# A change to a kernel

A Trainium2 kernel in Tile. Each change is traced through the code before it is run; then its result is given, and at the end why.

## The inputs

From the reference program:

~~~python
kernel_name = 'mk_recurrent_d1_jaxref_r4_cfdb0b'
_drawn_inputs = setup_inputs
def setup_inputs(seed: int=0):
    np.random.seed(seed)
    _w = jnp.asarray
    def _L0_attn_setup():
        import jax, jax.numpy as jnp
        import numpy as np
        B, T, D, H = (4, 512, 256, 16)
        HD = D // H
        def l2_norm(x, eps=1e-12):
            return x / jnp.maximum(jnp.linalg.norm(x, axis=-1, keepdims=True), eps)
        key = jax.random.key(seed)
        ks = jax.random.split(key, 11)
        std = 0.02
        w = lambda k, shape: jax.random.normal(k, shape, jnp.float32) * std
        return dict(x=jax.random.normal(ks[0], (B, T, D), jnp.float32), Wq=w(ks[1], (D, D)), Wk=w(ks[2], (D, D)), Wv=w(ks[3], (D, D)), Wgamma=w(ks[4], (D, H)), Wf1=w(ks[5], (D, HD)), Wf2=w(ks[6], (HD, D)), Wog1=w(ks[7], (D, HD)), Wog2=w(ks[8], (HD, D)), norm_w=jnp.ones((D,), jnp.float32), Wo=w(ks[9], (D, D)))
    _L0_attn_in = _L0_attn_setup()
    def _L0_ffn_setup():
        import jax, jax.numpy as jnp
        import numpy as np
        B, S, D = (2, 512, 256)
        E, K, DFF = (8, 2, 4 * 256)
        EPS_GATE = 1e-08
        EPS_LN = 1e-05
        key = jax.random.key(seed)
        ks = jax.random.split(key, 4)
        scaled = lambda k, shape, fan: jax.random.normal(k, shape, jnp.float32) / np.sqrt(fan).astype(np.float32)
        return {'x': jax.random.normal(ks[0], (B, S, D), jnp.float32), 'Wg': scaled(ks[1], (D, E), D), 'bg': jnp.zeros((E,), jnp.float32), 'W1': scaled(ks[2], (E, D, DFF), D), 'b1': jnp.zeros((E, DFF), jnp.float32), 'W2': scaled(ks[3], (E, DFF, D), DFF), 'b2': jnp.zeros((E, D), jnp.float32), 'gamma': jnp.ones((D,), jnp.float32), 'beta': jnp.zeros((D,), jnp.float32)}
    _L0_ffn_in = _L0_ffn_setup()
    _d = {'L0_attn_x': _L0_attn_in['x'], 'L0_attn_Wq': _L0_attn_in['Wq'], 'L0_attn_Wk': _L0_attn_in['Wk'], 'L0_attn_Wv': _L0_attn_in['Wv'], 'L0_attn_Wgamma': _L0_attn_in['Wgamma'], 'L0_attn_Wf1': _L0_attn_in['Wf1'], 'L0_attn_Wf2': _L0_attn_in['Wf2'], 'L0_attn_Wog1': _L0_attn_in['Wog1'], 'L0_attn_Wog2': _L0_attn_in['Wog2'], 'L0_attn_norm_w': _L0_attn_in['norm_w'], 'L0_attn_Wo': _L0_attn_in['Wo'], 'L0_ffn_Wg': _L0_ffn_in['Wg'], 'L0_ffn_bg': _L0_ffn_in['bg'], 'L0_ffn_W1': _L0_ffn_in['W1'], 'L0_ffn_b1': _L0_ffn_in['b1'], 'L0_ffn_W2': _L0_ffn_in['W2'], 'L0_ffn_b2': _L0_ffn_in['b2'], 'L0_ffn_gamma': _L0_ffn_in['gamma'], 'L0_ffn_beta': _L0_ffn_in['beta']}
    _x0 = _d['L0_attn_x']
    _d['L0_attn_x'] = jax.random.normal(jax.random.fold_in(jax.random.key(seed), 1), (8, 512, 256), dtype=_x0.dtype)
    del _x0
    return _d
def setup_inputs(seed=0):
    import zlib
    import numpy as np
    out = dict(_drawn_inputs(seed))
    spreads = {'L0_attn_norm_w': (1.0, 0.2),
     'L0_ffn_bg': (0.0, 0.1),
     'L0_ffn_b1': (0.0, 0.365),
     'L0_ffn_b2': (0.0, 0.1),
     'L0_ffn_gamma': (1.0, 0.2),
     'L0_ffn_beta': (0.0, 0.404)}
    factors = {'L0_attn_Wgamma': 8.0,
     'L0_attn_Wf1': 8.0,
     'L0_attn_Wf2': 8.0,
     'L0_attn_Wog1': 8.0,
     'L0_attn_Wog2': 8.0}
    for name, (base, spread) in spreads.items():
        noise = np.random.default_rng([zlib.crc32(name.encode()), seed]).standard_normal(out[name].shape)
        drawn = base * np.exp(spread * noise) if base else spread * noise
        out[name] = jnp.asarray(drawn.astype(out[name].dtype))
    for name, factor in factors.items():
        out[name] = (out[name] * factor).astype(out[name].dtype)
    return out
~~~

## The kernel

This version passes the check below. Parts that the changes do not touch are left out, as marked.

~~~python
from contextlib import ExitStack
from itertools import zip_longest
import concourse.bass as bass
import concourse.tile as tile
from concourse import mybir
from concourse.masks import make_identity
from concourse._compat import with_exitstack
F32 = mybir.dt.float32
I32 = mybir.dt.int32
AF = mybir.ActivationFunctionType
ALU = mybir.AluOpType
AX = mybir.AxisListType
PSUM = bass.MemoryType.PSUM
DRAM = bass.MemoryType.DRAM
P = 128
NB = 64
CS = [16, 16, 16, 16, 16, 16, 16, 16]
GC = 2
HB = 4
EARLY = 50.0
LEAD = 10.0
SLACK = 6
PART = 0.85
TS = 256
# ... lines 25 to 48 left out
):
    nc = tc.nc
    B, T, D = x.shape
    H = Wgamma.shape[1]
    HD = D // H
    E, _, DFF = W1.shape
    KD = D // P
    NF = DFF // P
    NTB = T // NB
    NP = B * NB // P
    NT = NTB * NP
    HP = P // HD
    SB = HB * HD
    NSB = P // SB
    NX = 2 * NT * P // TS + E - 1
    assert B * H == P and KD == 2 and 2 * NB == P and B * NB == 512 and NP == 4
    assert len(CS) == NTB and NSB <= 4 and 2 * SB <= P
    const = ctx.enter_context(tc.tile_pool(name="const", bufs=1))
    dram = ctx.enter_context(tc.tile_pool(name="dram", bufs=1, space=DRAM))
    ps_c = ctx.enter_context(tc.tile_pool(name="ps_c", bufs=1, space=PSUM))
    ps_p = ctx.enter_context(tc.tile_pool(name="ps_p", bufs=4, space=PSUM))
    def bank(name):
        return ps_p.tile([P, 512], F32, tag="ps", name=name)
    ident = const.tile([P, P], F32, name="ident")
    make_identity(nc, ident)
    eps = const.tile([P, 1], F32, name="eps")
    nc.gpsimd.memset(eps, 1e-5)
    ones = const.tile([P, P], F32, name="ones")
    nc.gpsimd.memset(ones, 1.0)
    upper = const.tile([P, P], F32, name="upper")
    nc.gpsimd.affine_select(
        upper, ones, pattern=[[1, P]], base=0, channel_multiplier=-1,
        compare_op=ALU.is_gt, fill=0.0,
    )
    heads = const.tile([P, HB], F32, name="heads")
    nc.vector.tensor_reduce(
        heads,
        ident.rearrange("p (s h k) -> p h s k", h=HB, k=HD),
        AX.XY,
        ALU.add,
    )
    DX = D + 16
    xs_dram = dram.tile([NX * TS, DX], F32, name="xs_dram")
    y_dram = dram.tile([NT * P + P, D], F32, name="y_dram")
    kqd_d, g_d, og_d, f1_d, v_d, fq_d, pc_d, kt_d, ro_d, o_d, att_d = ([] for _ in range(11))
    for s, C in enumerate(CS):
        for to, shape, name in (
            (kqd_d, [3, P, HD, NB], "kqd"),
            (g_d, [P, NB], "g"),
# ... lines 98 to 106 left out
        ):
            to.append(dram.tile(shape, F32, name=f"{name}_{s}"))
    share = const.tile([P, 2, NT], F32, name="share")
    slot = const.tile([P, 2, NT], I32, name="slot")
    free = const.tile([P, NX * TS // P - 2 * NT], I32, name="free")
    owner = const.tile([P, NX], I32, name="owner")
    bias = const.tile([P, NX, NF], F32, name="bias")
    wo_sb = const.tile([P, KD, D], F32, name="wo_sb")
    wog2_sb = const.tile([HD, D], F32, name="wog2_sb")
    gam_sb = const.tile([P, D], F32, name="gam_sb")
    bet_sb = const.tile([P, D], F32, name="bet_sb")
    bg_sb = const.tile([P, E], F32, name="bg_sb")
    sp = ctx.enter_context(tc.tile_pool(name="inner", bufs=2))
    vz = []
    for i in range(2):
        t = sp.tile([P, GC, 2 * D], F32, name=f"vz{i}", bufs=1)
        nc.gpsimd.memset(t, 0.0)
        vz.append(t)
    PC = ps_c.tile([P, 4, 4, P], F32, name="PC")
    nc.vector.memset(PC, 0.0)
    def rows_of(ap, s, bb):
        return ap.rearrange("(c bb) t d -> bb t c d", bb=2)[bb, s * NB : (s + 1) * NB]
    prologue = ctx.enter_context(ExitStack())
    tokens = prologue.enter_context(tc.tile_pool(name="tokens", bufs=1, side="right"))
    rows = tokens.tile([P, NT, DX], F32, name="rows")
    xn = rows[:, :, :D]
    nc.gpsimd.memset(rows[:, :, D:], 0.0)
    nc.gpsimd.iota(rows[:, :, D].bitcast(I32), [[P, NT]], base=0, channel_multiplier=1)
    b1T = tokens.tile([P, E * NF], F32, name="b1T")
    projecting = ExitStack()
    setup = projecting.enter_context(tc.tile_pool(name="setup", bufs=2, side="right"))
    def load_weight(name, w, n):
        t = setup.tile([P, KD, n], F32, name=name, bufs=1)
        nc.sync.dma_start(t, w.rearrange("(j p) n -> p j n", p=P))
        return t
    def load_tokens(s):
        for bb, queue in enumerate((nc.gpsimd if s % 2 else nc.sync, nc.scalar)):
            queue.dma_start(
                xn[bb * NB : (bb + 1) * NB, s * NP : (s + 1) * NP], rows_of(x, s, bb)
            )
    def norm(s):
        xt = xn[:, s * NP : (s + 1) * NP]
        mv = setup.tile([P, NP, 2], F32, name="mv")
        for n in range(NP):
            st = setup.tile([P, 6], F32, name="st", bufs=4)
            nc.vector.bn_stats(st, xt[:, n])
            nc.vector.bn_aggr(mv[:, n], st)
        rstd = setup.tile([P, NP], F32, name="rstd")
        nc.scalar.activation(rstd, mv[:, :, 1], AF.Sqrt, bias=eps)
        nc.vector.reciprocal(rstd, rstd)
        for n in range(NP):
            nc.vector.tensor_scalar(
                xt[:, n], xt[:, n], mv[:, n, 0:1], rstd[:, n : n + 1],
                ALU.subtract, ALU.mult,
            )
    FG = 96 + E
    wfg_sb = setup.tile([P, KD, FG], F32, name="wfg_sb", bufs=1)
    nc.gpsimd.memset(wfg_sb, 0.0)
    load_tokens(0)
    for lo, n, w in ((0, HD, Wf1), (32, H, Wgamma), (64, HD, Wog1), (96, E, Wg)):
        nc.sync.dma_start(
            wfg_sb[:, :, lo : lo + n], w.rearrange("(j p) n -> p j n", p=P)
        )
    for s in range(1, NTB):
        load_tokens(s)
    wf2_sb = setup.tile([HD, D], F32, name="wf2_sb", bufs=1)
# ... lines 173 to 177 left out
    b1r = setup.tile([E * NF, P], F32, name="b1r", bufs=1)
    nc.sync.dma_start(b1r, b1.rearrange("e (f p) -> (e f) p", p=P))
    gating = ExitStack()
    gp = gating.enter_context(tc.tile_pool(name="gate", bufs=1))
    b2_sb = gp.tile([P, 4, D], F32, name="b2_sb")
    nc.gpsimd.memset(b2_sb, 0.0)
    for q in range(4):
        for n in range(4):
            lo = 32 * q + E * n
            nc.gpsimd.dma_start(b2_sb[lo : lo + E, n], b2)
    zero = const.tile([P, DX], F32, name="zero")
    nc.gpsimd.memset(zero, 0.0)
    nc.gpsimd.iota(
        zero[:, D : D + 1].bitcast(I32), [[1, 1]], base=NT * P, channel_multiplier=1
    )
    pg = bank("pg")
    def transposed(s):
        xT = setup.tile([P, KD, B * NB], F32, name="xT")
        for j in range(KD):
            pt = bank("pt")
            for n in range(NP):
                nc.tensor.transpose(
                    pt[:, n * P : (n + 1) * P], xn[:, s * NP + n, j * P : (j + 1) * P], ident
                )
            nc.scalar.copy(xT[:, j], pt)
        return xT
    def project_by(w, xT, lo, hi):
        pp = bank("pp")
        for j in range(KD):
            nc.tensor.matmul(
                pp[: hi - lo], w[:, j, lo:hi], xT[:, j], start=(j == 0), stop=(j == KD - 1)
            )
        return pp
    def narrow(s, xT):
        pfg = project_by(wfg_sb, xT, 0, FG)
        gs = setup.tile([FG, B * NB], F32, name="gs", bufs=2)
        nc.scalar.copy(gs, pfg[:FG])
        for n in range(NP):
            nc.tensor.transpose(
                pg[:, (s * NP + n) * E : (s * NP + n + 1) * E],
                gs[96:FG, n * P : (n + 1) * P],
                ident[96:FG, 96:FG],
            )
        for lo, to in ((0, f1_d), (64, og_d)):
            nc.scalar.dma_start(to[s], gs[lo : lo + HD])
        nc.scalar.dma_start(
            g_d[s].rearrange("(b h) t -> h b t", h=H),
            gs[32 : 32 + H].rearrange("p (b t) -> p b t", b=B),
        )
    def project(s, xT):
        def stage():
            return setup.tile([P, B * NB], F32, tag="stage", name="st_p", bufs=3)
        def spread(dst, piece, src):
            rows = dst.rearrange("(b h) k t -> h k b t", h=H)[piece * HP : (piece + 1) * HP]
            nc.sync.dma_start(
                rows.rearrange("h k b t -> (h k) b t"), src.rearrange("p (b t) -> p b t", b=B)
            )
        f1 = setup.tile([HD, B * NB], F32, tag="gs", name="f1", bufs=2)
# ... lines 236 to 277 left out
    def route(gp, wide, hot1, hot2, both):
        shape = [P, NT, E]
        sums = [both]
        step = 1
        while step < NT:
            t = gp.tile(shape, F32, tag="sums", name="sums", bufs=2)
# ... lines 284 to 290 left out
        before = gp.tile(shape, F32, name="before")
        nc.vector.tensor_tensor(before, upto, both, ALU.subtract)
        pr = ps_p.tile([P, 512], F32, tag="ps", name="pr")
# ... lines 294 to 296 left out
        pn = ps_p.tile([P, 512], F32, tag="ps", name="pn")
        nc.tensor.matmul(pn[:, :E], ones, upto[:, NT - 1], start=True, stop=True)
        full = gp.tile([P, E], F32, name="full")
        whole = gp.tile([P, E], I32, name="whole")
        nc.vector.tensor_scalar_add(full, pn[:, :E], float(TS - 1))
        nc.vector.tensor_copy(whole, full)
        bits = TS.bit_length() - 1
# ... lines 304 to 308 left out
        step = 1
        while step < E:
            t = gp.tile([P, E], F32, tag="end", name="end", bufs=2)
# ... lines 312 to 315 left out
        base = gp.tile([P, E], F32, name="base")
        nc.vector.tensor_tensor(base, end, full, ALU.subtract)
        row = gp.tile(shape, F32, name="row")
# ... lines 319 to 324 left out
        rowf = gp.tile([P, 2, NT], F32, name="rowf")
        for i, hot in enumerate((hot1, hot2)):
            at = gp.tile(shape, F32, tag="sums", name="at", bufs=2)
            nc.vector.tensor_tensor(at, hot, row, ALU.mult)
            nc.vector.tensor_reduce(rowf[:, i], at, AX.X, ALU.add)
        nc.vector.tensor_copy(slot, rowf)
        count = gp.tile([P, E], F32, name="count")
        nc.vector.tensor_copy(count, pn[:, :E])
        spare = gp.tile([P, E], F32, name="spare")
        nc.vector.tensor_tensor(spare, full, count, ALU.subtract)
        left = spare
        step = 1
        while step < E:
            t = gp.tile([P, E], F32, tag="left", name="left", bufs=2)
            nc.vector.tensor_copy(t[:, :step], left[:, :step])
            nc.vector.tensor_tensor(t[:, step:], left[:, step:], left[:, : E - step], ALU.add)
            left = t
            step *= 2
        nc.vector.tensor_tensor(left, left, spare, ALU.subtract)
        NFREE = free.shape[1]
        nth = gp.tile([P, NFREE], I32, name="nth")
        nc.gpsimd.iota(nth, [[P, NFREE]], base=0, channel_multiplier=1)
        nthf = gp.tile([P, NFREE], F32, name="nthf")
        nc.vector.tensor_copy(nthf, nth)
        shape = [P, NFREE, E]
        skip = gp.tile(shape, F32, name="skip")
        nc.vector.tensor_tensor(
            skip,
            nthf.unsqueeze(2).to_broadcast(shape),
            left.unsqueeze(1).to_broadcast(shape),
            ALU.is_ge,
        )
        nc.vector.tensor_tensor(
            skip, skip, count.unsqueeze(1).to_broadcast(shape), ALU.mult
        )
        skipped = gp.tile([P, NFREE], F32, name="skipped")
        nc.vector.tensor_reduce(skipped, skip, AX.X, ALU.add)
        nc.vector.tensor_tensor(nthf, nthf, skipped, ALU.add)
        nc.vector.tensor_copy(free, nthf)
        first = gp.tile([P, NX], I32, name="first")
        nc.gpsimd.iota(first, [[TS, NX]], base=0, channel_multiplier=0)
        firstf = gp.tile([P, NX], F32, name="firstf")
        nc.vector.tensor_copy(firstf, first)
        tiles = [P, NX, E]
        past = gp.tile(tiles, F32, name="past")
# ... lines 370 to 375 left out
        which = gp.tile([P, NX], F32, name="which")
# ... lines 377 to 379 left out
        number = gp.tile([P, E], I32, name="number")
        nc.gpsimd.iota(number, [[1, E]], base=0, channel_multiplier=0)
        numberf = gp.tile([P, E], F32, name="numberf")
        nc.vector.tensor_copy(numberf, number)
        nc.vector.tensor_tensor(
            past,
            which.unsqueeze(2).to_broadcast(tiles),
            numberf.unsqueeze(1).to_broadcast(tiles),
            ALU.is_equal,
        )
        pick = [P, NX, NF, E]
        picked = gp.tile(pick, F32, name="picked")
        nc.vector.tensor_tensor(
            picked,
            past.unsqueeze(2).to_broadcast(pick),
            b1T.rearrange("p (e f) -> p f e", e=E).unsqueeze(1).to_broadcast(pick),
            ALU.mult,
        )
        nc.vector.tensor_reduce(bias, picked, AX.X, ALU.add)
    def start_sums(gp, cw):
        nb = P // E
        cwT = gp.tile([P, NT // nb, P], F32, name="cwT")
        pc = bank("pc").rearrange("p (m t) -> p m t", t=P)
        for m in range(NT // nb):
            nc.tensor.transpose(
                pc[:, m], cw[:, m * nb : (m + 1) * nb].rearrange("p n e -> p (n e)"), ident
            )
        nc.vector.tensor_copy(cwT, pc[:, : NT // nb])
        for m in range(NT // nb):
            for q in range(4):
                at = slice(32 * q, 32 * q + 32)
                for k in range(0, 4, 2):
                    pb2 = bank("pb2")
                    nc.tensor.matmul(
                        pb2, cwT[at, m], b2_sb[at, k : k + 2].rearrange("p n d -> p (n d)"),
                        start=True, stop=True,
                    )
                    st = setup.tile([P, B * NB], F32, tag="stage", name="st_b", bufs=3)
                    nc.vector.tensor_copy(st, pb2)
                    n = m * nb + 4 * q + k
                    nc.sync.dma_start(
                        y_dram[n * P : (n + 2) * P].rearrange("(n p) d -> p n d", p=P),
                        st.rearrange("p (n d) -> p n d", n=2),
                    )
    def gate(gp, pg):
        if True:
            shape = [P, NT, E]
            def wide(t):
                return t.unsqueeze(2).to_broadcast(shape)
            rank = gp.tile([P, E], F32, name="rank")
            for e in range(E):
                nc.gpsimd.memset(rank[:, e : e + 1], float(E - e))
            lg = gp.tile(shape, F32, name="lg")
            nc.vector.tensor_tensor(
                lg,
                pg[:, : NT * E].rearrange("p (n e) -> p n e", e=E),
                bg_sb.unsqueeze(1).to_broadcast(shape),
                ALU.add,
            )
            m = gp.tile([P, NT], F32, name="m")
            nc.vector.tensor_reduce(m, lg, AX.X, ALU.max)
            nc.vector.tensor_tensor(lg, lg, wide(m), ALU.subtract)
            w = gp.tile(shape, F32, name="w")
            nc.scalar.activation(w, lg, AF.Exp)
            tot = gp.tile([P, NT], F32, name="tot")
            nc.vector.tensor_reduce(tot, w, AX.X, ALU.add)
            nc.vector.reciprocal(tot, tot)
            nc.vector.tensor_tensor(w, w, wide(tot), ALU.mult)
            def first_of_largest(v, name):
                top = gp.tile([P, NT], F32, name=f"top{name}")
                nc.vector.tensor_reduce(top, v, AX.X, ALU.max)
                hot = gp.tile(shape, F32, name=f"hot{name}")
                nc.vector.tensor_tensor(hot, v, wide(top), ALU.is_equal)
                nc.vector.tensor_tensor(
                    hot, hot, rank.unsqueeze(1).to_broadcast(shape), ALU.mult
                )
                first = gp.tile([P, NT], F32, name=f"first{name}")
                nc.vector.tensor_reduce(first, hot, AX.X, ALU.max)
                nc.vector.tensor_tensor(hot, hot, wide(first), ALU.is_equal)
                return top, hot
            top1, hot1 = first_of_largest(w, "1")
            rest = gp.tile(shape, F32, name="rest")
            nc.vector.scalar_tensor_tensor(rest, hot1, -2.0, w, ALU.mult, ALU.add)
            top2, hot2 = first_of_largest(rest, "2")
            cw = gp.tile(shape, F32, name="cw")
            nc.vector.tensor_tensor(cw, hot1, hot2, ALU.add)
            den = gp.tile([P, NT], F32, name="den")
            nc.vector.tensor_tensor(den, top1, top2, ALU.add)
            nc.vector.tensor_scalar_add(den, den, 1e-8)
            nc.vector.reciprocal(den, den)
            nc.vector.tensor_tensor(share[:, 0], top1, den, ALU.mult)
            nc.vector.tensor_tensor(share[:, 1], top2, den, ALU.mult)
            nc.vector.tensor_copy(rows[:, :, D + 1], share[:, 0])
            route(gp, wide, hot1, hot2, cw)
            nc.vector.tensor_tensor(hot1, hot1, wide(share[:, 0]), ALU.mult)
            nc.vector.tensor_tensor(hot2, hot2, wide(share[:, 1]), ALU.mult)
            nc.vector.tensor_tensor(hot1, hot1, hot2, ALU.add)
            start_sums(gp, hot1)
    def scatter():
        moves = [(slot[:, 0, n : n + 1], rows[:, n]) for n in range(NT)]
        moves += [(free[:, n : n + 1], zero) for n in range(free.shape[1])]
        moves += [(slot[:, 1, n : n + 1], rows[:, n]) for n in range(NT)]
        for m, (to, what) in enumerate(moves):
            if m == len(moves) - NT:
                nc.gpsimd.tensor_copy(rows[:, :, D + 1], share[:, 1])
            ins = nc.gpsimd.indirect_dma_start(
                out=xs_dram[:, :],
                out_offset=bass.IndirectOffsetOnAxis(ap=to, axis=0),
                in_=what,
                in_offset=None,
            )
            tc.declare_no_dep(ins.ins, group="scatter", reason="no two have the same row")
            tc.add_to_no_dep_group("scatter", ins.ins)
    def behind(ins, first):
        tc.add_manual_dep(
            ins.ins,
            first.ins.name,
            mybir.DependencyInfo(mybir.DependencyClass.NoSync, mybir.DependencyReason.DATA),
            reason="the transfer that it waits for has that long",
        )
    def op(size):
        return 0.08 + size / 960
    made, now = {}, {}
    def fetch(s):
        raw = sp.tile([P, 3, HD, NB], F32, tag="raw", name="raw", bufs=1)
        nc.sync.dma_start(
            raw.rearrange("p n k t -> p n (k t)"), kqd_d[s].rearrange("n p k t -> p n (k t)")
        )
        g = sp.tile([P, NB], F32, name="g")
        nc.sync.dma_start(g, g_d[s])
        made[s] = raw, g
    def turn_keys(s):
        raw, g = made[s]
        X = sp.tile([P, 3, NB, HD], F32, name="X", bufs=1)
        for m in (0, 2, 1):
            nc.scalar.copy(X[:, m], raw[:, m].rearrange("p k t -> p t k"))
        sq = scratch([NB, HD], "scratch_q", NB * HD)
        nc.scalar.activation(sq, X[:, 0], AF.Square)
        nc.scalar.activation(g, g, AF.Sigmoid)
        made[s] = X, g, sq
    def scratch(shape, tag, room):
        t = sp.tile([P, room], F32, tag=tag, name=tag, bufs=1)
        size = 1
        for m in shape:
            size *= m
        axes = "abcd"[: len(shape)]
        return t[:, :size].rearrange(
            f"p ({' '.join(axes)}) -> p {' '.join(axes)}", **dict(zip(axes, shape))
        )
    def paired(one, other):
        for a, b in zip_longest(one, other, fillvalue=None):
            cost = 0.0
            for f in (a, b):
                if f is not None:
                    f()
                    cost += f.cost
            yield cost
    class Do:
        def __init__(self, cost, f, *args):
            self.cost, self.f, self.args = cost, f, args
        def __call__(self):
            self.f(*self.args)
    def fine(s):
        C = CS[s]
        n = NB // C
        W = C + HD
        X, g, sq = made[s]
        k, d = X[:, 0], X[:, 2]
        rn = sp.tile([P, NB], F32, name="rn")
# ... lines 549 to 553 left out
        dec = sp.tile([P, n, C, HD], F32, name="dec", bufs=1)
        nc.vector.tensor_copy(dec[:, :, 0], dc[:, :, 0])
        nc.vector.reciprocal(rn, rn)
        Z = sp.tile([P, n, C, W], F32, name="Z", bufs=3)
# ... lines 558 to 563 left out
        fq = sp.tile([P, HD, n, 2, C], F32, tag="raw", name="fq", bufs=1)
        A = sp.tile([P, n, C, C], F32, name="A", bufs=1)
        FA = sp.tile([P, 2 * B, n, 2 * C], F32, name="FA")
        PcF = sp.tile([P, 2 * B, n], F32, name="PcF")
        pcs = sp.tile([P, HD, n], F32, name="pcs")
        step = X.rearrange("p n (c i) k -> p n i c k", i=C)
        def product(m, i, upto, tag):
            pr = scratch([n, upto, HD], tag, NB * HD)
            nc.vector.tensor_tensor(
                pr,
                Z[:, :, :upto, C:],
                step[:, m, i].unsqueeze(2).to_broadcast([P, n, upto, HD]),
                ALU.mult,
            )
            return pr
        sums = []
        def reduce_one():
            if sums:
                to, pr = sums.pop(0)
                now["work"] = nc.vector.tensor_reduce(to, pr, AX.X, ALU.add)
# ... lines 584 to 613 left out
    def hand_over(s, l):
        C = CS[s]
# ... lines 616 to 630 left out
    def solve(s, lo, hi, tag):
        C = CS[s]
        n = hi - lo
        W = C + HD
        Z, A = (t[:, lo:hi] for t in made[s][2:4])
        kept = {}
        def product(l, w):
            pr = kept[l] = scratch([n, l, w], tag, NB * HD)
            nc.vector.tensor_tensor(
                pr,
                Z[:, :, l, l:].unsqueeze(2).to_broadcast([P, n, l, w]),
                A[:, :, l, :l].unsqueeze(3).to_broadcast([P, n, l, w]),
                ALU.mult,
            )
        def add(l):
            now["work"] = nc.vector.tensor_tensor(Z[:, :, :l, l:], Z[:, :, :l, l:], kept.pop(l), ALU.add)
            if lo == 0:
                hand_over(s, l)
            if l == 1 and hi == NB // C:
                nc.sync.dma_start(
                    kt_d[s].rearrange("t p k -> p t k"),
                    made[s][2].rearrange("p c j w -> p (c j) w")[:, :, C:],
                )
                solved.append(s)
# ... lines 655 to 659 left out
    def fine_cost(s):
        C = CS[s]
        n = NB // C
        return (
            8 * op(NB * HD)
            + C * op(n * HD)
            + sum(5 * op(n * (i + 1) * HD) for i in range(C))
            + sum(2 * op(n * l * (C + HD - l)) for l in range(1, C))
        )
# ... lines 669 to 671 left out
    def open_chain(pool):
        cp.append(pool)
        for s, c in groups[:2]:
            load_values(s, c)
    def begin_chain():
        S = cp[0].tile([P, 4, 4, SB], F32, name="S")
        nc.vector.memset(S, 0.0)
        now["S"] = S
    def load_values(s, c):
        C = CS[s]
        VZ = vz[groups.index((s, c)) % 2]
        for q in range(4):
            nc.sync.dma_start(
                VZ[32 * q : 32 * q + C],
                v_d[s][q, c * C : (c + GC) * C].rearrange("(c i) b d -> i c (b d)", i=C),
            )
        now["values", s, c] = VZ
    def load_keys(s, c):
        C = CS[s]
        KT = cp[0].tile([P, 2 * D], F32, name="KT")
        for q in range(4):
            nc.sync.dma_start(
                KT[32 * q : 32 * q + C],
                kt_d[s][c * C : (c + 1) * C, 32 * q : 32 * q + 32].rearrange("i p k -> i (p k)"),
            )
        now["keys", s, c] = KT
# ... lines 698 to 700 left out
    def by_state(s, c):
        C = CS[s]
        FA, PcF = made[s][:2]
        S = now["S"]
# ... lines 705 to 715 left out
        if not last(s, c):
            dec = cp[0].tile([P, 4, 4, SB], F32, name="sdec", bufs=1)
# ... lines 718 to 723 left out
    def store_chunks():
        for store in pending:
            store()
        pending.clear()
    def last(s, c):
        return s == NTB - 1 and c == NB // CS[s] - 1
    def add_v(s, c):
        C = CS[s]
        if c % 2 == 0:
            now["RO"] = cp[0].tile([P, 2, 2 * D], F32, name="RO")
        RO = now["RO"]
        ro = RO[:, c % 2]
        shape = "p (m b v) -> p m b v"
# ... lines 737 to 743 left out
        def store():
            if 2 * C == 32:
                nc.gpsimd.dma_start(
                    ro_d[s].rearrange("q r c d -> (q r) c d")[:, c - 1 : c + 1], RO
                )
                return
            for q in range(4):
                nc.gpsimd.dma_start(
                    ro_d[s][q, :, c - 1 : c + 1], RO[32 * q : 32 * q + 2 * C]
                )
# ... lines 754 to 759 left out
    def by_keys(s, c):
        C = CS[s]
# ... lines 762 to 773 left out
    def renew():
        S = cp[0].tile([P, 4, 4, SB], F32, name="S")
# ... lines 776 to 786 left out
    def parts(s):
        n = NB // CS[s]
        if s < NTB - 2:
            return [(0, n)]
        if s == NTB - 2:
            return [(0, n // 2), (n // 2, n)]
        return [(0, n // 2), (n // 2, n * 3 // 4), (n * 3 // 4, n)]
    def load_output(s, lo, hi):
        C = CS[s]
        if lo == 0:
            now["R", s] = cp[0].tile([P, C, NB // C, HD], F32, name="R", bufs=1)
        R = now["R", s]
# ... lines 799 to 808 left out
    def output(s, lo, hi, tag):
        C = CS[s]
        n = hi - lo
        Z = made[s][2][:, lo:hi]
        R = now["R", s][:, :, lo:hi]
        if lo == 0:
            now["O", s] = cp[0].tile([P, NB // C, C, HD], F32, name="O", bufs=1)
        O = now["O", s][:, lo:hi]
        kept = {}
        def product(j):
            shape = [P, n, C - j, HD]
            pr = kept[j] = scratch([n, C - j, HD], tag, NB * HD) if j else O
            nc.vector.tensor_tensor(
                pr,
                Z[:, :, j, j:C].unsqueeze(3).to_broadcast(shape),
                R[:, j].unsqueeze(2).to_broadcast(shape),
                ALU.mult,
            )
        def add(j):
            o = O[:, :, j:]
            now["work"] = nc.vector.tensor_tensor(o, o, kept.pop(j), ALU.add)
        def store():
            at = slice(lo * C, hi * C)
            nc.sync.dma_start(
                o_d[s][at].rearrange("t b (h v) -> (b h) t v", v=HD),
                O.rearrange("p c i v -> p (c i) v"),
            )
            if hi == NB // C:
                written.append(s)
# ... lines 838 to 843 left out
    def output_cost(s):
        C = CS[s]
        return sum(2 * op(NB // C * i * HD) for i in range(1, C)) + op(NB * HD)
    written, loaded, attended, gated = [], [], [], {}
    LATE = (NTB - 2, NTB - 1)
    WAIT = "nothing to do yet"
    def experts(mp):
        def load_weights(t):
            e = nc.sync.value_load(owner[0:1, t : t + 1], min_val=0, max_val=E - 1)
            w1 = mp.tile([P, KD, DFF], F32, name="w1")
            nc.sync.dma_start(w1, W1[bass.ds(e, 1)].rearrange("o (j p) f -> p (o j) f", p=P))
            w2 = mp.tile([P, NF, D], F32, name="w2")
            nc.sync.dma_start(w2, W2[bass.ds(e, 1)].rearrange("o (f p) d -> p (o f) d", p=P))
            return w1, w2
        def load_rows(t):
            xs = mp.tile([P, TS // P, DX], F32, name="xs", bufs=4)
            nc.sync.dma_start(
                xs, xs_dram[t * TS : (t + 1) * TS].rearrange("(n p) d -> p n d", p=P)
            )
            return xs
        def turn(xs):
            pt = bank("pt").rearrange("p (j t) -> p j t", j=KD)
            for j in range(KD):
                for n in range(TS // P):
                    nc.tensor.transpose(
                        pt[:, j, n * P : (n + 1) * P], xs[:, n, j * P : (j + 1) * P], ident
                    )
            xT = mp.tile([P, KD, TS], F32, name="xT_s")
            nc.scalar.copy(xT, pt)
            return xT
        def add_to_sums(xs, n, y):
            nc.gpsimd.indirect_dma_start(
                out=y_dram[:, :],
                out_offset=bass.IndirectOffsetOnAxis(
                    ap=xs[:, n, D : D + 1].bitcast(I32), axis=0
                ),
                in_=y,
                in_offset=None,
                compute_op=ALU.add,
            )
        now_xs, nxt = load_rows(0), load_rows(1)
        w1, w2 = load_weights(0)
        xT = turn(now_xs)
        yield 0.9
        for t in range(NX):
            xs = now_xs
            hs = []
            for f in range(0, NF, 2):
                ph = bank("ph").rearrange("p (k t) -> p k t", k=2)
                h = mp.tile([P, 2, TS], F32, name="h", bufs=6)
                hs.append(h)
# ... lines 895 to 914 left out
            for n in range(TS // P):
# ... lines 916 to 924 left out
                y = mp.tile([P, D], F32, name="y", bufs=4)
                nc.scalar.activation(y, py, AF.Identity, scale=xs[:, n, D + 1 : D + 2])
                add_to_sums(xs, n, y)
# ... lines 928 to 933 left out
    def moments(pool, t, i, mv):
        st = pool.tile([P, 6], F32, name="st_f", bufs=4)
        nc.vector.bn_stats(st, t)
        nc.vector.bn_aggr(mv[:, i], st)
    def deviation(pool, mv):
        r = pool.tile([P, 2, NP], F32, name="r", bufs=4)
        nc.scalar.activation(r[:, 0], mv[:, :, 1], AF.Sqrt, bias=eps)
        yield 0.5
        nc.vector.reciprocal(r[:, 0], r[:, 0])
        nc.vector.scalar_tensor_tensor(r[:, 1], mv[:, :, 0], -1.0, r[:, 0], ALU.mult, ALU.mult)
        return r
    def normed(t, i, r):
        nc.scalar.activation(
            t, t, AF.Identity, bias=r[:, 1, i : i + 1], scale=r[:, 0, i : i + 1]
        )
    def attend(s):
        pool = cp[0]
        o = pool.tile([P, NP, D], F32, name="o_f", bufs=1)
        t = pool.tile([P, NP, D], F32, tag="t_f", name="by_state", bufs=1)
        for bb in range(2):
# ... lines 954 to 960 left out
        og1 = pool.tile([HD, B * NB], F32, name="og1", bufs=1)
# ... lines 962 to 966 left out
        sg = pool.tile([P, NP, D], F32, tag="t_f", name="sg", bufs=1)
# ... lines 968 to 977 left out
        mv = pool.tile([P, NP, 2], F32, name="mv_f", bufs=1)
# ... lines 979 to 985 left out
        zT = pool.tile([P, NP, KD, P], F32, tag="t_f", name="zT", bufs=1)
# ... lines 987 to 1020 left out
    def fetch_sums(fp, s):
        g = fp.tile([P, NP, D], F32, name="g", bufs=NTB)
        nc.sync.dma_start(
            g,
            y_dram[s * NP * P : (s + 1) * NP * P].rearrange("(n p) d -> p n d", p=P),
        )
        return g
    def finish(fp, s, g):
        mv = fp.tile([P, NP, 2], F32, name="mv_g", bufs=4)
# ... lines 1030 to 1036 left out
        wide = [P, NP, D]
# ... lines 1038 to 1045 left out
        while s not in attended:
            yield WAIT
        att = fp.tile([P, NP, D], F32, name="att_f", bufs=3)
# ... lines 1049 to 1052 left out
        for bb in range(2):
            nc.gpsimd.dma_start(
                rows_of(out, s, bb), g[bb * NB : (bb + 1) * NB], accum_op=ALU.add
            )
    gate(gp, pg)
    gating.close()
    scatter()
# ... lines 1060 to 1063 left out
    nw_sb = setup.tile([P, KD], F32, name="nw_sb", bufs=1)
# ... lines 1065 to 1068 left out
    class Work:
        def __init__(self, lanes):
            self.lanes = lanes
            self.queue = []
            self.credit = 0.0
            self.turn = 0
        def spend(self, share):
            self.credit += share
            waiting = 0
            while self.queue and self.credit > 0 and waiting < self.lanes:
                self.turn = (self.turn + 1) % min(self.lanes, len(self.queue))
                cost = next(self.queue[self.turn], None)
# ... lines 1081 to 1084 left out
                else:
                    self.credit -= cost
                    waiting = 0
            if not self.queue or waiting:
                self.credit = 0.0
    def both(share, other):
        for _ in range(8):
            inner.spend(share / 8)
            between.spend(share / 16)
            beside.spend(other / 8)
    late = ExitStack()
    def everything_else():
# ... lines 1097 to 1106 left out
        with tc.tile_pool(name="moe", bufs=2, side="right") as mp:
            yield from experts(mp)
        fp = late.enter_context(tc.tile_pool(name="fin", bufs=2, side="right"))
# ... lines 1110 to 1115 left out
    def with_output(s):
        n = NB // CS[s]
        if s < 2:
            return paired(
                solve(s, 0, n // 2, "scratch_a"), solve(s, n // 2, n, "scratch_o")
            )
        return paired(
            solve(s, 0, n, "scratch_a"), output(s - 2, 0, NB // CS[s - 2], "scratch_o")
        )
    def attention():
        for s in range(NTB):
            while s not in written:
                yield WAIT
            yield from attend(s)
# ... lines 1130 to 1136 left out
        while (s, 0) not in loaded:
# ... lines 1138 to 1142 left out
        while (s, 0) not in loaded:
# ... lines 1144 to 1150 left out
    def stretch(s):
        C = CS[s]
        n = NB // C
        while s not in solved:
# ... lines 1155 to 1186 left out
    open_chain(ctx.enter_context(tc.tile_pool(name="chain", bufs=2)))
# ... lines 1188 to 1190 left out
    while 0 not in solved:
# ... lines 1192 to 1207 left out
_INS = [
# ... lines 1209 to 1212 left out
_OUTS = [((8, 512, 256), 'float32')]
def kernel(**inputs):
# ... lines 1215 to 1221 left out
    for name in _INS:
        a = _np.ascontiguousarray(inputs[name])
        arrays[f"in_{name}_dram"] = a
        args.append(nc.dram_tensor(f"in_{name}_dram", a.shape, _mybir.dt.from_np(a.dtype), kind="ExternalInput").ap())
    for i, (shape, dtype) in enumerate(_OUTS):
        dt = _mybir.dt.from_np(_np.dtype(dtype))
        args.append(nc.dram_tensor(f"out_{i}_dram", shape, dt, kind="ExternalOutput").ap())
# ... lines 1229 to 1234 left out
~~~

## The check

Each version is built for the chip and then run in the instruction-level simulator with its race detector on. The run must end, and the outputs must be finite and agree with the reference within bounds. A version can fail by a data race, a semaphore race, a deadlock, NaN or inf, wrong values, a read of memory that it has not written, or a refusal by the build. The simulator fills memory that was never written with NaN and refuses most reads of bytes that still belong to an earlier tile. Tile gives a tile its slot at its first write; tiles of one tag take their slots in the order in which the code first writes them, while other ready work may be reordered; a deadlock over slots is found when the kernel is built.

## Change 1, to the kernel above

~~~diff
--- before.py
+++ after.py
@@ -87,8 +87,7 @@
         AX.XY,
         ALU.add,
     )
-    DX = D + 16
-    xs_dram = dram.tile([NX * TS, DX], F32, name="xs_dram")
+    xn_dram = dram.tile([NT * P, D], F32, name="xn_dram")
     y_dram = dram.tile([NT * P + P, D], F32, name="y_dram")
     kqd_d, g_d, og_d, f1_d, v_d, fq_d, pc_d, kt_d, ro_d, o_d, att_d = ([] for _ in range(11))
     for s, C in enumerate(CS):
@@ -106,9 +105,10 @@
             (att_d, [B // 2, P, D], "att"),
         ):
             to.append(dram.tile(shape, F32, name=f"{name}_{s}"))
-    share = const.tile([P, 2, NT], F32, name="share")
-    slot = const.tile([P, 2, NT], I32, name="slot")
-    free = const.tile([P, NX * TS // P - 2 * NT], I32, name="free")
+    NR = NX * TS // P
+    source = const.tile([P, NR], I32, name="source")
+    target = const.tile([P, NR], I32, name="target")
+    weight = const.tile([P, NR], F32, name="weight")
     owner = const.tile([P, NX], I32, name="owner")
     bias = const.tile([P, NX, NF], F32, name="bias")
     wo_sb = const.tile([P, KD, D], F32, name="wo_sb")
@@ -128,10 +128,7 @@
         return ap.rearrange("(c bb) t d -> bb t c d", bb=2)[bb, s * NB : (s + 1) * NB]
     prologue = ctx.enter_context(ExitStack())
     tokens = prologue.enter_context(tc.tile_pool(name="tokens", bufs=1, side="right"))
-    rows = tokens.tile([P, NT, DX], F32, name="rows")
-    xn = rows[:, :, :D]
-    nc.gpsimd.memset(rows[:, :, D:], 0.0)
-    nc.gpsimd.iota(rows[:, :, D].bitcast(I32), [[P, NT]], base=0, channel_multiplier=1)
+    xn = tokens.tile([P, NT, D], F32, name="xn")
     b1T = tokens.tile([P, E * NF], F32, name="b1T")
     projecting = ExitStack()
     setup = projecting.enter_context(tc.tile_pool(name="setup", bufs=2, side="right"))
@@ -140,7 +137,7 @@
         nc.sync.dma_start(t, w.rearrange("(j p) n -> p j n", p=P))
         return t
     def load_tokens(s):
-        for bb, queue in enumerate((nc.gpsimd if s % 2 else nc.sync, nc.scalar)):
+        for bb, queue in enumerate((nc.sync, nc.gpsimd)):
             queue.dma_start(
                 xn[bb * NB : (bb + 1) * NB, s * NP : (s + 1) * NP], rows_of(x, s, bb)
             )
@@ -159,9 +156,12 @@
                 xt[:, n], xt[:, n], mv[:, n, 0:1], rstd[:, n : n + 1],
                 ALU.subtract, ALU.mult,
             )
+        nc.sync.dma_start(
+            xn_dram[s * NP * P : (s + 1) * NP * P].rearrange("(n p) d -> p n d", p=P), xt
+        )
     FG = 96 + E
     wfg_sb = setup.tile([P, KD, FG], F32, name="wfg_sb", bufs=1)
-    nc.gpsimd.memset(wfg_sb, 0.0)
+    nc.vector.memset(wfg_sb, 0.0)
     load_tokens(0)
     for lo, n, w in ((0, HD, Wf1), (32, H, Wgamma), (64, HD, Wog1), (96, E, Wg)):
         nc.sync.dma_start(
@@ -185,11 +185,15 @@
         for n in range(4):
             lo = 32 * q + E * n
             nc.gpsimd.dma_start(b2_sb[lo : lo + E, n], b2)
-    zero = const.tile([P, DX], F32, name="zero")
-    nc.gpsimd.memset(zero, 0.0)
-    nc.gpsimd.iota(
-        zero[:, D : D + 1].bitcast(I32), [[1, 1]], base=NT * P, channel_multiplier=1
-    )
+    places = gp.tile([P, P], F32, name="places")
+    numbers = gp.tile([P, NT], F32, name="numbers")
+    junk = gp.tile([P, 1], F32, name="junk")
+    for t, pattern, base, step in (
+        (places, [[1, P]], 0, 0), (numbers, [[P, NT]], 1, 1), (junk, [[1, 1]], NT * P, 1)
+    ):
+        ti = gp.tile(list(t.shape), I32, name="whole_" + t.name if hasattr(t, "name") else "wt")
+        nc.gpsimd.iota(ti, pattern, base=base, channel_multiplier=step)
+        nc.vector.tensor_copy(t, ti)
     pg = bank("pg")
     def transposed(s):
         xT = setup.tile([P, KD, B * NB], F32, name="xT")
@@ -219,8 +223,8 @@
                 ident[96:FG, 96:FG],
             )
         for lo, to in ((0, f1_d), (64, og_d)):
-            nc.scalar.dma_start(to[s], gs[lo : lo + HD])
-        nc.scalar.dma_start(
+            nc.sync.dma_start(to[s], gs[lo : lo + HD])
+        nc.sync.dma_start(
             g_d[s].rearrange("(b h) t -> h b t", h=H),
             gs[32 : 32 + H].rearrange("p (b t) -> p b t", b=B),
         )
@@ -327,40 +331,6 @@
             at = gp.tile(shape, F32, tag="sums", name="at", bufs=2)
             nc.vector.tensor_tensor(at, hot, row, ALU.mult)
             nc.vector.tensor_reduce(rowf[:, i], at, AX.X, ALU.add)
-        nc.vector.tensor_copy(slot, rowf)
-        count = gp.tile([P, E], F32, name="count")
-        nc.vector.tensor_copy(count, pn[:, :E])
-        spare = gp.tile([P, E], F32, name="spare")
-        nc.vector.tensor_tensor(spare, full, count, ALU.subtract)
-        left = spare
-        step = 1
-        while step < E:
-            t = gp.tile([P, E], F32, tag="left", name="left", bufs=2)
-            nc.vector.tensor_copy(t[:, :step], left[:, :step])
-            nc.vector.tensor_tensor(t[:, step:], left[:, step:], left[:, : E - step], ALU.add)
-            left = t
-            step *= 2
-        nc.vector.tensor_tensor(left, left, spare, ALU.subtract)
-        NFREE = free.shape[1]
-        nth = gp.tile([P, NFREE], I32, name="nth")
-        nc.gpsimd.iota(nth, [[P, NFREE]], base=0, channel_multiplier=1)
-        nthf = gp.tile([P, NFREE], F32, name="nthf")
-        nc.vector.tensor_copy(nthf, nth)
-        shape = [P, NFREE, E]
-        skip = gp.tile(shape, F32, name="skip")
-        nc.vector.tensor_tensor(
-            skip,
-            nthf.unsqueeze(2).to_broadcast(shape),
-            left.unsqueeze(1).to_broadcast(shape),
-            ALU.is_ge,
-        )
-        nc.vector.tensor_tensor(
-            skip, skip, count.unsqueeze(1).to_broadcast(shape), ALU.mult
-        )
-        skipped = gp.tile([P, NFREE], F32, name="skipped")
-        nc.vector.tensor_reduce(skipped, skip, AX.X, ALU.add)
-        nc.vector.tensor_tensor(nthf, nthf, skipped, ALU.add)
-        nc.vector.tensor_copy(free, nthf)
         first = gp.tile([P, NX], I32, name="first")
         nc.gpsimd.iota(first, [[TS, NX]], base=0, channel_multiplier=0)
         firstf = gp.tile([P, NX], F32, name="firstf")
@@ -387,6 +357,8 @@
             numberf.unsqueeze(1).to_broadcast(tiles),
             ALU.is_equal,
         )
+        return rowf, past
+    def pick_bias(gp, past):
         pick = [P, NX, NF, E]
         picked = gp.tile(pick, F32, name="picked")
         nc.vector.tensor_tensor(
@@ -396,6 +368,61 @@
             ALU.mult,
         )
         nc.vector.tensor_reduce(bias, picked, AX.X, ALU.add)
+    def invert(gp, rowf, share):
+        both = 2 * NT
+        rowf = rowf.rearrange("p i n -> p (i n)")
+        rowi = gp.tile([P, both], I32, name="rowi")
+        nc.vector.tensor_copy(rowi, rowf)
+        part = gp.tile([P, 2, both], I32, name="part")
+        bits = P.bit_length() - 1
+        nc.vector.tensor_scalar(part[:, 0], rowi, P - 1, None, ALU.bitwise_and)
+        nc.vector.tensor_scalar(part[:, 1], rowi, bits, None, ALU.arith_shift_right)
+        lohi = gp.tile([P, 2, both], F32, name="lohi")
+        nc.vector.tensor_copy(lohi, part)
+        gets = gp.tile([P, 2, 2, NT], F32, name="gets")
+        nc.vector.tensor_copy(gets[:, 0, 0], numbers)
+        nc.vector.tensor_copy(gets[:, 0, 1], numbers)
+        nc.vector.tensor_copy(gets[:, 1], share)
+        gets = gets.rearrange("p v i n -> p v (i n)")
+        pi = bank("pi").rearrange("p (v r) -> p v r", v=4)[:, :2, :NR]
+        G = 8
+        for c in range(0, both, G):
+            lows = [P, G, P]
+            L = gp.tile(lows, F32, name="L", bufs=2)
+            nc.vector.tensor_tensor(
+                L,
+                places.unsqueeze(1).to_broadcast(lows),
+                lohi[:, 0, c : c + G].unsqueeze(2).to_broadcast(lows),
+                ALU.is_equal,
+            )
+            highs = [P, G, NR]
+            V = gp.tile([P, G, 2, NR], F32, name="V", bufs=2)
+            hit = gp.tile(highs, F32, name="hit", bufs=2)
+            nc.vector.tensor_tensor(
+                hit,
+                places[:, :NR].unsqueeze(1).to_broadcast(highs),
+                lohi[:, 1, c : c + G].unsqueeze(2).to_broadcast(highs),
+                ALU.is_equal,
+            )
+            for v in range(2):
+                nc.vector.tensor_tensor(
+                    V[:, :, v],
+                    hit,
+                    gets[:, v, c : c + G].unsqueeze(2).to_broadcast(highs),
+                    ALU.mult,
+                )
+            for k in range(G):
+                nc.tensor.matmul(
+                    pi, L[:, k], V[:, k], start=(c + k == 0), stop=(c + k == both - 1)
+                )
+        none = gp.tile([P, NR], F32, name="none")
+        nc.vector.tensor_scalar(none, pi[:, 0], 0.0, None, ALU.is_equal)
+        at = gp.tile([P, NR], F32, name="at_row")
+        nc.vector.tensor_scalar(at, pi[:, 0], -1.0, 0.0, ALU.add, ALU.max)
+        nc.vector.tensor_copy(source, at)
+        nc.vector.scalar_tensor_tensor(at, none, junk, at, ALU.mult, ALU.add)
+        nc.vector.tensor_copy(target, at)
+        nc.vector.tensor_copy(weight, pi[:, 1])
     def start_sums(gp, cw):
         nb = P // E
         cwT = gp.tile([P, NT // nb, P], F32, name="cwT")
@@ -415,7 +442,7 @@
                         start=True, stop=True,
                     )
                     st = setup.tile([P, B * NB], F32, tag="stage", name="st_b", bufs=3)
-                    nc.vector.tensor_copy(st, pb2)
+                    nc.scalar.copy(st, pb2)
                     n = m * nb + 4 * q + k
                     nc.sync.dma_start(
                         y_dram[n * P : (n + 2) * P].rearrange("(n p) d -> p n d", p=P),
@@ -467,29 +494,16 @@
             nc.vector.tensor_tensor(den, top1, top2, ALU.add)
             nc.vector.tensor_scalar_add(den, den, 1e-8)
             nc.vector.reciprocal(den, den)
+            share = gp.tile([P, 2, NT], F32, name="share")
             nc.vector.tensor_tensor(share[:, 0], top1, den, ALU.mult)
             nc.vector.tensor_tensor(share[:, 1], top2, den, ALU.mult)
-            nc.vector.tensor_copy(rows[:, :, D + 1], share[:, 0])
-            route(gp, wide, hot1, hot2, cw)
+            rowf, past = route(gp, wide, hot1, hot2, cw)
+            invert(gp, rowf, share)
+            pick_bias(gp, past)
             nc.vector.tensor_tensor(hot1, hot1, wide(share[:, 0]), ALU.mult)
             nc.vector.tensor_tensor(hot2, hot2, wide(share[:, 1]), ALU.mult)
             nc.vector.tensor_tensor(hot1, hot1, hot2, ALU.add)
             start_sums(gp, hot1)
-    def scatter():
-        moves = [(slot[:, 0, n : n + 1], rows[:, n]) for n in range(NT)]
-        moves += [(free[:, n : n + 1], zero) for n in range(free.shape[1])]
-        moves += [(slot[:, 1, n : n + 1], rows[:, n]) for n in range(NT)]
-        for m, (to, what) in enumerate(moves):
-            if m == len(moves) - NT:
-                nc.gpsimd.tensor_copy(rows[:, :, D + 1], share[:, 1])
-            ins = nc.gpsimd.indirect_dma_start(
-                out=xs_dram[:, :],
-                out_offset=bass.IndirectOffsetOnAxis(ap=to, axis=0),
-                in_=what,
-                in_offset=None,
-            )
-            tc.declare_no_dep(ins.ins, group="scatter", reason="no two have the same row")
-            tc.add_to_no_dep_group("scatter", ins.ins)
     def behind(ins, first):
         tc.add_manual_dep(
             ins.ins,
@@ -856,10 +870,15 @@
             nc.sync.dma_start(w2, W2[bass.ds(e, 1)].rearrange("o (f p) d -> p (o f) d", p=P))
             return w1, w2
         def load_rows(t):
-            xs = mp.tile([P, TS // P, DX], F32, name="xs", bufs=4)
-            nc.sync.dma_start(
-                xs, xs_dram[t * TS : (t + 1) * TS].rearrange("(n p) d -> p n d", p=P)
-            )
+            xs = mp.tile([P, TS // P, D], F32, name="xs", bufs=4)
+            for n in range(TS // P):
+                r = t * (TS // P) + n
+                nc.gpsimd.indirect_dma_start(
+                    out=xs[:, n],
+                    out_offset=None,
+                    in_=xn_dram[:, :],
+                    in_offset=bass.IndirectOffsetOnAxis(ap=source[:, r : r + 1], axis=0),
+                )
             return xs
         def turn(xs):
             pt = bank("pt").rearrange("p (j t) -> p j t", j=KD)
@@ -871,11 +890,11 @@
             xT = mp.tile([P, KD, TS], F32, name="xT_s")
             nc.scalar.copy(xT, pt)
             return xT
-        def add_to_sums(xs, n, y):
+        def add_to_sums(r, y):
             nc.gpsimd.indirect_dma_start(
                 out=y_dram[:, :],
                 out_offset=bass.IndirectOffsetOnAxis(
-                    ap=xs[:, n, D : D + 1].bitcast(I32), axis=0
+                    ap=target[:, r : r + 1], axis=0
                 ),
                 in_=y,
                 in_offset=None,
@@ -886,7 +905,6 @@
         xT = turn(now_xs)
         yield 0.9
         for t in range(NX):
-            xs = now_xs
             hs = []
             for f in range(0, NF, 2):
                 ph = bank("ph").rearrange("p (k t) -> p k t", k=2)
@@ -923,8 +941,9 @@
                         stop=(f == NF - 1),
                     )
                 y = mp.tile([P, D], F32, name="y", bufs=4)
-                nc.scalar.activation(y, py, AF.Identity, scale=xs[:, n, D + 1 : D + 2])
-                add_to_sums(xs, n, y)
+                r = t * (TS // P) + n
+                nc.scalar.activation(y, py, AF.Identity, scale=weight[:, r : r + 1])
+                add_to_sums(r, y)
                 if n == 0:
                     yield 3.9
             if ahead:
@@ -1056,7 +1075,6 @@
             )
     gate(gp, pg)
     gating.close()
-    scatter()
     nc.sync.dma_start(wog2_sb, Wog2)
     nc.sync.dma_start(gam_sb, gamma.partition_broadcast(P))
     nc.sync.dma_start(bet_sb, beta.partition_broadcast(P))
~~~

### Trace

1. Hunks in order.
 - `xs_dram` gives way to `xn_dram` [4096, 256]; `DX` is removed.
 - `share`, `slot` and `free` leave const; `source`, `target` and `weight` [P, NR] enter.
 - `rows` becomes `xn` [P, 32, 256]; its memset and iota go.
 - `load_tokens` uses the sync and gpsimd queues.
 - `norm` stores `xt` into `xn_dram`.
 - The `wfg_sb` memset moves to vector.
 - `zero` is replaced by `places`, `numbers` and `junk` in the gate pool.
 - The `narrow` stores move to sync.
 - `route` loses the slot/free part and returns `rowf, past`; `pick_bias` holds its old tail.
 - `invert` is new: tiles `L`, `V`, `hit` and PSUM bank `pi`.
 - `start_sums` copies `pb2` on scalar.
 - `gate` allocates `share` in `gp` and calls the new functions; `scatter` and its call go.
 - `load_rows` gathers; `add_to_sums` uses `target`; the scale uses `weight`.

2. Constants. T=512 and NB=64 give NTB=8; B=8, NP=4, NT=32. NX = 2·32·128/256 + 7 = 39. NR = 39·256/128 = 78. Rows run 0..9983, so the high part `row >> 7` is 0..77 and the low part 0..127.

3. Iota tiles. `places` is 0..127 along the free axis on every partition. `numbers` is 1 + p + 128n, so 1..4096. `junk` is 4096 + p. Does `"whole_" + t.name if hasattr(t, "name") else "wt"` matter? The expression is either a name per tile or "wt". In the second case three tiles share one slot, each freed after its `tensor_copy`, in written order. Neither choice blocks.

4. `invert`, first trip c=0. `L[p, k, lo]` is 1 where lo equals the row's low part; `hit[p, k, hi]` is 1 where hi equals its high part. `V[:, :, 0]` = hit·number and `V[:, :, 1]` = hit·share. `lohi` comes from `part`, written in both halves by the two integer operations. `gets` is written at [0,0], [0,1] and [1] before it is flattened, in the same (i n) order as `rowf`. All sources are present.

5. Matmul: `pi, L[:, k], V[:, k]`. Stationary is [128,128], moving is [128, 2, 78] = 156 columns. The output at offsets 0..77 and 128..205 lies in one 2 KiB bank. start holds at c+k=0; the middle trip c=32 has neither flag; the last, c=56, k=7, gives 63 = both−1, so stop. Does another group clear the bits? `pi` has its own bank of tag "ps", and the Trainium skill's PSUM page limits the clear to that bank and its written quadrants. Columns 78..127 are never read.

6. Result: out[lo, v, hi] sums over partitions and assignments. Each assignment owns a distinct row, so each element is one value or 0. Row t·256+n·128+p sits at partition p, column 2t+n, which is exactly `r = t * (TS // P) + n`. The removed loads used "(n p)", the same map. The values need 13 bits in fp32 operands, and the share is selected by multiplication with 1. No rounding issue follows from the printed dtypes.

7. `none`, `at`: an empty row gives at = max(0−1, 0) = 0, so `source` 0. Then `none*junk + at` = 4096+p. A used row gives number−1 in both. `source` stays in 0..4095 and `target` in 0..4223, the size of `y_dram`. An empty row now carries token 0 with weight 0, so y is 0 for finite py. The discarded rows match those formerly named by `zero`.

8. Operand legality: vector reads of `pi` have one PSUM tensor input. `junk` is a [P,1] F32 scalar. `nc.scalar.copy(st, pb2)` is PSUM to SBUF on an engine that may do it. The gpsimd work touches no PSUM. All close.

9. Bank slots: tag "ps" has 4. `pg` is read early in `gate`; `pr` and `pn` are consumed inside `route` (`full` is the printed reader of `pn`, and the later `count` read is gone). `pi` is the fourth, and `pc` and `pb2` find freed slots. No circular need appears.

10. Gather: `in_=xn_dram[:, :]` is written by `norm` for slices s·512..s·512+511, 8 slices covering 4096 rows. Who orders the read behind the write? Both name the one DRAM tile, so Tile puts a wait on the store's completion; the Trainium skill's DMA page says that wait is what orders dependent DMAs. Where `norm` is called is left out, but `narrow` for every slice reads normalised tokens before `gate`. Trip t=0 uses columns 0 and 1, t=19 uses 38 and 39, t=38 uses 76 and 77. Both halves of `xs` are written before `turn`.

11. `add_to_sums`: are target rows unique in one DMA? One column belongs to one expert's 256-row tile, where a token appears once, and junk rows differ by p. Repeated junk rows fall in different DMAs on the same `y_dram` access, which Tile orders. The scatter's no-dependency group is removed, so ordering only tightens. The removed `xs = now_xs` has no printed reader left in the loop; part of the loop is left out.

12. The `share` lifetime: it is written in `gate`, read by `invert` and the `hot1`/`hot2` products, and all of that precedes `gating.close()`. `source`, `target` and `weight` live in const and survive it.

13. Space while the gate pool is open. Added: L 2·4096, V 2·4992, hit 2·2496, places and its integer form 1024, the rest about 2.7 KB: near 27 KB. Removed: 2048 from `rows`, 1088 from `zero`, under 2 KB more. Visible totals if all of "inner" is reserved: inner about 96 KB, const 9 KB, gate 56 KB, tokens 33 KB, setup about 28 KB, around 222 KB against roughly 213 KB usable. Does this fail for certain? It assumes slots of `inner` that are first written after `gating.close()` are already held beside the gate pool. Given slots at first write, only `vz` (8 KB) of `inner` must exist then. The printed code does not settle that, so the sum is a risk and no finding.

14. Queue moves: `load_tokens`, the `narrow` stores and the `wfg_sb` memset keep the same tiles and writers, so the tracked dependencies follow them. In `load_tokens` the two halves are disjoint partitions.

15. Weighing: the index inversion, accumulation flags, row map and junk targets all agree. The riskiest new access is the gather from `xn_dram` by `source`, closed by the clamp `ALU.add, ALU.max` and the store in `norm`. The remaining doubt is a build refusal for space in the gate phase. The forecast is a pass, with that reserve.

Verdict before the run: it passes the check (chance of passing: 66 in 100).

### Result

The version was refused by the build.

~~~text
ValueError: Not enough space for pool "gate" with 54.375 kb per partition, max_allocated=0 in MemoryType.SB. There was 46.09375 kb per partition left
  Pool allocated at kernel.py:181
  line 1248, in kernel: recurrent_attn_moe_kernel(tc, *args)
~~~

## Trying a fix

Step 13 raised this shortage and dismissed it: pool `gate` needs 55,680 bytes and has 47,200, so 8,480 are missing. The double-buffered `L`, `V` and `hit` of `invert` take 23,168 of the demand. A repair must free 8,480 there; halving `G` frees 11,584 and keeps both buffers and all products.

~~~diff
--- before.py
+++ after.py
@@ -386,5 +386,5 @@
         gets = gets.rearrange("p v i n -> p v (i n)")
         pi = bank("pi").rearrange("p (v r) -> p v r", v=4)[:, :2, :NR]
-        G = 8
+        G = 4
         for c in range(0, both, G):
             lows = [P, G, P]
~~~

With `G = 4` the pool needs 44,096 bytes of 47,200, leaving 3,104. Sixteen trips of four still issue 64 matmuls; start holds at `c + k` = 0 and stop at 63, so `pi` gets the same sums. The new risk is small: more trips rotate the same two buffers. A second fault in the gathers or a later pool could still show, but tokens and const are smaller than before the change. Chance of passing: 84 in 100.

The patched version passed the check.

The run confirms that the build accepts the pool and that the gathers, the index inversion and the later pools pass the check; the patched version was not run on a chip. The patch cures the fault and gives up only the size of a batch, four columns a trip. "A repair must free 8,480 there" is too narrow: `picked` alone holds 9,984 bytes of the same pool, and bytes freed in another SBUF pool open at that point count as well.

## Why change 1 failed

A pool is placed with its full size, every tag times its `bufs`, beside all pools still open. The rule comes from the message, which compares the whole of `gate` with the space left where `gp` is opened.

Before the change the recounted tiles of `gate` came to 29,248 bytes. `rows` and the const tiles took 2,752 bytes more then, so 44,448 were left: the pool fitted with room. That margin protected these lines, and the tiles of `invert` used it up.

On a chip. The build refuses this version, so no program exists and nothing reaches a chip.

The trace in hindsight. Step 13 went wrong. It counted about 56 KB for `gate` and a total of 222 KB against 213 usable, then dropped the result: "Given slots at first write, only `vz` (8 KB) of `inner` must exist then."

That confused when a tile takes a slot inside its pool with how much space the pool takes. The message treats `gate` as one block.

The printed code showed the order: `sp` is entered on `ctx` before `gp` is opened, and its large tiles are visible, among them `Z` at 3·8192 bytes and `X` and `raw` at 12288 each. The trace's own excess of about 9 KB lay close to the real shortfall. Step 15 repeated the error by keeping the excess as a mere doubt.

To carry over. When a change adds multi-buffered tiles to a pool opened beside others, add the full sizes (every tag times its `bufs`) of all pools open at that point; first-write slot timing inside a pool does not shrink what the pool reserves.
